# A change to a kernel

A Trainium2 kernel in Tile. Each change is traced through the code before it is run; then its result is given, and at the end why.

## The inputs

The reference program's inputs, by name, type and shape:

~~~text
L0_attn_x: float32 [16, 512, 128]
L0_attn_k1: float32 [16, 128]
L0_attn_k2: float32 [16, 128]
L0_attn_k3: float32 [16, 128]
L0_attn_a1: float32 [16, 64, 1]
L0_attn_a2: float32 [16, 64, 1]
L0_attn_b1: float32 [16, 64, 1]
L0_attn_b2: float32 [16, 64, 1]
L0_attn_c: float32 [16, 64, 1]
L0_attn_value_weight: float32 [16, 128, 64]
L0_attn_output_weight: float32 [16, 128, 64]
L0_ffn_Wr: float32 [128, 8]
L0_ffn_br: float32 [8]
L0_ffn_W1: float32 [8, 128, 256]
L0_ffn_b1: float32 [8, 256]
L0_ffn_W2: float32 [8, 256, 128]
L0_ffn_b2: float32 [8, 128]
L1_attn_Wqkv: float32 [384, 128]
L1_attn_Wout: float32 [128, 128]
L1_attn_Wpos: float32 [16, 4]
L1_attn_coeffs: float32 [4, 101]
L1_ffn_gate_w: float32 [8, 128]
L1_ffn_shared_gate: float32 [256, 128]
L1_ffn_shared_up: float32 [256, 128]
L1_ffn_shared_down: float32 [128, 256]
L1_ffn_r_gate: float32 [8, 256, 128]
L1_ffn_r_up: float32 [8, 256, 128]
L1_ffn_r_down: float32 [8, 128, 256]
~~~

## The kernel

This version passes the check below. Lines that stand in the diff are not repeated here, as marked.

~~~python
from contextlib import ExitStack
import numpy as np
import concourse.bass as bass
import concourse.tile as tile
from concourse import mybir
from concourse._compat import with_exitstack
# ... lines 7 to 12 stand in the diff
P = 128
B, N, W = 16, 512, 128
NT = N // P
H0, A0, P0 = 16, 64, 64
HA = H0 * A0
E0, F0 = 8, 256
H1, D1 = 16, 8
NG = 4
NFILT, NTAPS, RES = 4, 101, 64
# ... lines 22 to 27 stand in the diff
TWOPI_HI = 6.28125
TWOPI_LO = 0.0019353071795864769
PI_BELOW = 3.1415925
ROUND = 1.5 * 2.0**23
@with_exitstack
def block_kernel(ctx: ExitStack, tc: tile.TileContext, d, out: bass.AP):
    nc = tc.nc
    cp = ctx.enter_context(tc.tile_pool(name="const", bufs=1))
    dp = ctx.enter_context(tc.tile_pool(name="dram", bufs=1, space=bass.MemoryType.DRAM))
    ps = ctx.enter_context(tc.tile_pool(name="ps", bufs=3, space=bass.MemoryType.PSUM))
    psa = ctx.enter_context(tc.tile_pool(name="psa", bufs=2, space=bass.MemoryType.PSUM))
    def pair(name):
        return ps.tile([P, 2, N], F32, tag="pair", name=name)
    def bank(name):
        return psa.tile([P, N], F32, tag="one", name=name)
    def load(name, shape, src=None, pool=cp):
        t = pool.tile(shape, F32, tag=name, name=name)
        nc.sync.dma_start(t, d[name] if src is None else src)
        return t
    ident = cp.tile([P, P], F32, tag="ident", name="ident")
    make_identity(nc, ident)
    ones = cp.tile([P, P], F32, tag="ones", name="ones")
    nc.gpsimd.memset(ones, 1.0)
    tri = cp.tile([P, P], F32, tag="tri", name="tri")
    nc.gpsimd.affine_select(
# ... lines 53 to 58 stand in the diff
    for i in range(2):
        v = cp.tile([P, NT, H1 * VW + 32 - VW], F32, tag=f"vaug{i}", name=f"vaug{i}")
        nc.gpsimd.memset(v, 0.0)
        for t in range(NT):
            nc.gpsimd.memset(
                v[:, t, : H1 * VW].rearrange("p (h c) -> p h c", c=VW)[:, :, D1:], 1.0
            )
        vaug.append(v)
        m = cp.tile([P, NT, P], F32, tag=f"mpad{i}", name=f"mpad{i}")
        nc.gpsimd.memset(m, 0.0)
        mpad.append(m)
    p1 = cp.tile([P, NT, H0], F32, tag="p1", name="p1")
    p2e = cp.tile([P, NT, H0], F32, tag="p2e", name="p2e")
    bias = cp.tile([P, H1, BIASW], F32, tag="bias", name="bias")
    bias16 = bias.bitcast(BF16)
    ident16 = cp.tile([P, P], BF16, tag="ident16", name="ident16")
    nc.vector.tensor_copy(ident16, ident)
    def clip(dst, src):
        nc.vector.tensor_scalar(dst, src, -20.0, 20.0, ALU.max, ALU.min)
    with tc.tile_pool(name="setup", bufs=1) as sp:
        ab = load("ab", [P, 4, 8], pool=sp)
        lin = load("lin", [P, N], d["lin"].partition_broadcast(P), pool=sp)
        cblk = load("cblk", [P, 8, H0], pool=sp)
        taps = load("taps", [NTAPS, NFILT], pool=sp)
        fir = load("fir", [NTAPS, RES], pool=sp)
        wpos = load("wpos", [NFILT, H1], pool=sp)
        dist = load("dist", [RES, 2 * N], pool=sp)
        k3 = load("k3", [P, 3 * H0])
        vw = load("vw", [P, HA])
        ow = load("ow", [P, HA // P, W])
# ... lines 89 to 107 stand in the diff
            for half in range(2):
                arg = sp.tile([P, 4, N], F32, tag="arg", name=f"arg{which}{half}", bufs=2)
                for c in range(4):
                    j = 4 * half + c
                    nc.vector.tensor_scalar(
                        arg[:, c, :], lin, ab[:, which, j : j + 1],
                        ab[:, 2 + which, j : j + 1], ALU.mult, ALU.add,
                    )
                turns = sp.tile([P, 4, N], F32, tag="turns", name=f"turns{which}{half}")
                nc.vector.tensor_scalar(turns, arg, INV2PI, ROUND, ALU.mult, ALU.add)
                nc.vector.tensor_scalar(turns, turns, ROUND, None, ALU.subtract)
                for part in (TWOPI_HI, TWOPI_LO):
                    nc.vector.scalar_tensor_tensor(
                        arg, turns, -part, arg, ALU.mult, ALU.add
                    )
                nc.vector.tensor_scalar(arg, arg, -PI_BELOW, PI_BELOW, ALU.max, ALU.min)
                sn = sp.tile([P, 4, N], F32, tag="sn", name=f"sn{which}{half}", bufs=2)
                nc.scalar.activation(sn, arg, AF.Sin)
                sines.append(sn)
            for t in range(NT):
                for j in range(8):
                    nc.tensor.matmul(
                        acc[:, t * H0 : (t + 1) * H0],
                        sines[j // 4][:, j % 4, t * P : (t + 1) * P],
                        cblk[:, j, :],
                        start=(j == 0), stop=(j == 7),
                    )
            av = acc[:, : NT * H0].rearrange("p (t h) -> p t h", h=H0)
            if which == 0:
                nc.vector.tensor_copy(p1, av)
            else:
                clip(p2e, av)
                nc.scalar.activation(p2e, p2e, AF.Exp)
        t1 = bank("fir_ps")
        nc.tensor.matmul(t1[:NFILT, :RES], taps, fir, start=True, stop=True)
        s1 = sp.tile([NFILT, RES], F32, tag="s1", name="s1")
        nc.vector.tensor_copy(s1, t1[:NFILT, :RES])
        t2 = bank("mix_ps")
        nc.tensor.matmul(t2[:RES, :H1], s1, wpos, start=True, stop=True)
        s2 = sp.tile([RES, H1], F32, tag="s2", name="s2")
        nc.vector.tensor_copy(s2, t2[:RES, :H1])
        s3 = sp.tile([H1, 2 * N], F32, tag="s3", name="s3")
        for half in range(2):
            t3 = bank(f"dist_ps{half}")
            nc.tensor.matmul(
                t3[:H1, :], s2, dist[:, half * N : (half + 1) * N], start=True, stop=True
            )
            nc.vector.tensor_copy(s3[:, half * N : (half + 1) * N], t3[:H1, :])
        line = dp.tile([H1, 2 * N], F32, tag="line", name="line")
        nc.sync.dma_start(line, s3)
        flip = sp.tile([P, P], F32, tag="flip", name="flip")
        nc.gpsimd.affine_select(
            out=flip, in_=ones, compare_op=ALU.is_equal, fill=0.0, base=1 - P,
            pattern=[[1, P]], channel_multiplier=1,
        )
        for h in range(H1):
            slid = sp.tile([P, BIASW], F32, tag="slid", name=f"slid{h}", bufs=3)
            nc.sync.dma_start(
                slid,
                bass.AP(line.tensor, line.offset + h * 2 * N, [[1, P], [1, BIASW]]),
            )
            for half in range(2):
                cut = slice(half * BIASW // 2, (half + 1) * BIASW // 2)
                t4 = bank(f"turn_ps{h}_{half}")
                nc.tensor.matmul(
                    t4[:, : BIASW // 2], flip, slid[:, cut], start=True, stop=True
                )
                nc.vector.tensor_copy(bias[:, h, cut], t4[:, : BIASW // 2])
    wp = ctx.enter_context(tc.tile_pool(name="work", bufs=2))
# ... lines 177 to 183 stand in the diff
    def tok(ap):
        return ap.rearrange("p (t w) -> p t w", w=W)
    def col(t):
        return slice(t * P, (t + 1) * P)
    def layernorm(x, name):
        st = small("st", f"st_{name}", NT, 6)
        mv = small("mv", f"mv_{name}", NT, 2)
        for t in range(NT):
            nc.vector.bn_stats(st[:, t, :], x[:, t, :])
            nc.vector.bn_aggr(mv[:, t, :], st[:, t, :])
        rs = small("rs", f"rs_{name}", NT)
        nc.gpsimd.tensor_scalar(rs, mv[:, :, 1], EPS, None, ALU.add)
        nc.gpsimd.tensor_tensor(rs, rs, mhalf, ALU.pow)
        for t in range(NT):
            nc.vector.tensor_scalar(
                x[:, t, :], x[:, t, :], mv[:, t, 0:1], rs[:, t : t + 1],
                ALU.subtract, ALU.mult,
            )
    def transposed(x, name):
# ... lines 203 to 229 stand in the diff
        for t in range(NT):
            nc.tensor.matmul(scv[:, t, :], xt[:, col(t)], k3, start=True, stop=True)
        ex = small("ex", f"ex_{b}", NT, 48)
        nc.vector.tensor_tensor(ex[:, :, :H0], scv[:, :, :H0], p1, ALU.add)
        nc.vector.tensor_copy(ex[:, :, H0:], scv[:, :, H0:])
        clip(ex, ex)
        nc.scalar.activation(ex, ex, AF.Exp)
        e, dg, xg = ex[:, :, :H0], ex[:, :, H0 : 2 * H0], ex[:, :, 2 * H0 :]
        ce = bank(f"ce_{b}")
        cev = ce[:, : NT * H0].rearrange("p (t h) -> p t h", h=H0)
        for t in range(NT):
            for s in range(t + 1):
                nc.tensor.matmul(
                    cev[:, t, :], tri if s == t else ones, e[:, s, :],
                    start=(s == 0), stop=(s == t),
                )
        gg = small("gg", f"gg_{b}", NT, H0)
        nc.vector.tensor_tensor(gg, p2e, xg, ALU.mult)
        den = small("den", f"den_{b}", NT, H0)
        nc.vector.tensor_tensor(den, cev, gg, ALU.mult)
        nc.vector.tensor_tensor(den, den, dg, ALU.add)
        nc.vector.reciprocal(den, den)
        nc.vector.tensor_tensor(gg, gg, den, ALU.mult)
        own = small("own", f"own_{b}", NT, H0)
        nc.vector.reciprocal(own, e)
        nc.vector.tensor_tensor(own, own, dg, ALU.mult)
        nc.vector.tensor_tensor(own, own, den, ALU.mult)
        y = bank(f"y0_{b}")
        carry = None
        def heads(s, t):
            return s[:, t, :].unsqueeze(2).to_broadcast([P, H0, A0])
        def split(s):
            return s.rearrange("p f (h a) -> p (f h) a", a=A0)
        def sums(t):
            nonlocal carry
            n = f"{b}_{t}"
            pv = pair(f"pv_{n}")
            for hf in range(2):
                nc.tensor.matmul(
                    pv[:, hf, :], xt[:, col(t)], vw[:, hf * N : (hf + 1) * N],
                    start=True, stop=True,
                )
            ev = wide2("w2", f"ev_{n}")
            nc.vector.tensor_tensor(split(ev), split(pv), heads(e, t), ALU.mult)
            cum = pair(f"cum_{n}")
            for hf in range(2):
                nc.tensor.matmul(cum[:, hf, :], tri, ev[:, hf, :], start=True, stop=(t == 0))
                if t:
                    nc.tensor.matmul(
                        cum[:, hf, :], ones, carry[:, hf, :], start=False, stop=True
                    )
            if t == 0:
                carry = ev
            elif t == 1:
                s = wide2("carry", f"carry_{n}", 1)
                nc.gpsimd.tensor_tensor(s, carry, ev, ALU.add)
                carry = s
            elif t == 2:
                nc.gpsimd.tensor_tensor(carry, carry, ev, ALU.add)
            self_ = wide2("w2", f"self_{n}")
            nc.gpsimd.tensor_tensor(split(self_), split(ev), heads(own, t), ALU.mult)
            return cum, self_
        def mixed(t, cum, self_):
            n = f"{b}_{t}"
            o = wide2("w2", f"o0_{n}")
            nc.vector.tensor_tensor(split(o), split(cum), heads(gg, t), ALU.mult)
            nc.vector.tensor_tensor(o, o, self_, ALU.add)
            po = pair(f"po_{n}")
            for hf in range(2):
                for c in range(4):
                    nc.tensor.transpose(po[:, hf, col(c)], o[:, hf, col(c)], ident)
            ot = wide2("w2", f"ot0_{n}")
            nc.scalar.copy(ot, po)
            for hf in range(2):
                for c in range(4):
                    nc.tensor.matmul(
                        y[:, col(t)], ot[:, hf, col(c)], ow[:, 4 * hf + c, :],
                        start=(hf == 0 and c == 0), stop=(hf == 1 and c == 3),
# ... lines 308 to 365 stand in the diff
        pv = bank(f"pv1_{b}")
        for t in range(NT):
            nc.tensor.matmul(pv[:, col(t)], xt[:, col(t)], wv, start=True, stop=True)
        nc.scalar.copy(
# ... lines 370 to 376 stand in the diff
            nc.tensor.matmul(pq[:, 0, :], wq[:, g, :], xt, start=True, stop=True)
            nc.tensor.matmul(pq[:, 1, :], wk[:, g, :], xt, start=True, stop=True)
            q = wide("q", f"q_{n}")
            nc.scalar.activation(q, pq[:, 0, :], AF.Copy, scale=D1 ** -0.5)
            k = wide("k", f"k_{n}")
            nc.scalar.activation(k, pq[:, 1, :], AF.Identity, bias=kone)
            qr = wp.tile([P, N], BF16, tag="qr", name=f"qr_{n}")
            nc.scalar.copy(qr, q)
            kr = wp.tile([P, N], BF16, tag="kr", name=f"kr_{n}")
            nc.scalar.copy(kr, k)
            return q, k, qr, kr
        def maxima(g, it, qr, kr):
            u = (NT - 1 - it) * P
            top = mpad[g % 2].rearrange("p t (j c) -> p t j c", c=32)[:, it, :, D1]
            for jp in range(2):
                s = pair(f"s_{b}_{g}_{it}_{jp}")
                for i in range(2):
                    nc.tensor.matmul(
                        s[:, i, :], ident16, bias16[:, 4 * g + 2 * jp + i, 2 * u + 1 : 2 * (u + N) : 2],
                        start=True, stop=False,
                    )
                for i in range(2):
                    r = slice(64 * jp + 32 * i, 64 * jp + 32 * i + 32)
                    nc.tensor.matmul(
                        s[:, i, :], qr[r, col(it)], kr[r, :], start=False, stop=True
                    )
                nc.vector.tensor_reduce(
                    top[:, 2 * jp : 2 * jp + 2], s, AX.X, ALU.max, negate=True
                )
        def shifted(g, q):
            pm = bank(f"pm_{b}_{g}")
            for it in range(NT):
                nc.tensor.transpose(pm[:, col(it)], mpad[g % 2][:, it, :], ident)
            nc.vector.tensor_tensor(q, q, pm, ALU.add)
        def weighted(g, jt, q, k, acc):
            u = (NT - 1 - jt) * P
            s = [pair(f"st_{b}_{g}_{jt}_{jp}") for jp in range(2)]
            for jp in (1, 0):
                for i in range(2):
                    r = slice(64 * jp + 32 * i, 64 * jp + 32 * i + 32)
                    nc.tensor.matmul(
                        s[jp][:, i, :], k[r, col(jt)], q[r, :], start=True, stop=True
                    )
            p = []
            for jp in range(2):
                h = 4 * g + 2 * jp
                p.append(wide2("w2", f"p_{b}_{g}_{jt}_{jp}"))
                nc.vector.tensor_tensor(p[jp], s[jp], bias[:, h : h + 2, u : u + N], ALU.add)
                nc.scalar.activation(p[jp], p[jp], AF.Exp)
            for j in range(4):
                h = 4 * g + j
                nc.tensor.matmul(
                    acc[32 * j : 32 * j + 32, :], va[:, jt, h * VW : h * VW + 32],
                    p[j // 2][:, j % 2, :],
                    start=(jt == 0), stop=(jt == NT - 1),
                )
        def normalised(g, acc):
# ... lines 434 to 440 stand in the diff
            rc = small("rc", f"rc_{n}", NT, 4)
            nc.vector.reciprocal(rc, puv[:, :, :, D1])
            nc.vector.tensor_tensor(
                o[:, :, 32 * g : 32 * g + 32].rearrange("p t (j c) -> p t j c", c=D1),
                puv[:, :, :, :D1],
                rc.unsqueeze(3).to_broadcast([P, NT, 4, D1]),
                ALU.mult,
            )
# ... lines 449 to 454 stand in the diff
            acc = bank(f"av_{b}_{g}")
            for t in range(NT):
# ... lines 457 to 462 stand in the diff
        ot = transposed(o, f"o1_{b}")
        y = bank(f"y1_{b}")
# ... lines 465 to 520 stand in the diff
    return t.reshape(W, NG, P)
def _layouts(v):
    pre0, pre1 = "L0_attn_", "L1_attn_"
    f0, f1 = "L0_ffn_", "L1_ffn_"
    x = v[pre0 + "x"]
    wqkv = v[pre1 + "Wqkv"]
    cblk = np.zeros((2, P0, 8, H0), np.float32)
    b2 = np.zeros((NT, 32, NT, W), np.float32)
    for t in range(NT):
        b2[t, :E0, t] = v[f0 + "b2"]
    for h in range(H0):
        cblk[h % 2, :, h // 2, h] = v[pre0 + "c"][h, :, 0]
    ramp = np.linspace(0.0, 1.0, RES, dtype=np.float32)
    fir = np.zeros((NTAPS, RES), np.float32)
    for t in range(RES):
        fir[t, t:] = ramp[: RES - t]
    away = np.abs(np.arange(2 * N) - (N - 1)).astype(np.float32) / np.float32(N - 1)
    at = np.clip(np.round(away * np.float32(RES - 1)).astype(np.int32), 0, RES - 1)
    dist = (np.arange(RES)[:, None] == at[None, :]).astype(np.float32)
    kone = np.zeros((NG, 32, 1), np.float32)
    kone[:, D1] = 1.0
    def up(routed, shared):
        return np.concatenate([routed, shared[None]]).transpose(2, 0, 1)
    down = np.concatenate([v[f1 + "r_down"], v[f1 + "shared_down"][None]])
    return {
        "x": x.reshape(B * N, W),
        "xt": x.reshape(B * N, W).T,
        "ab": np.stack(
            [v[pre0 + k].reshape(8, P).T for k in ("a1", "a2", "b1", "b2")], axis=1
        ),
        "lin": np.linspace(0.0, 1.0, N, dtype=np.float32),
        "cblk": cblk.reshape(P, 8, H0),
        "k3": np.concatenate([v[pre0 + k] for k in ("k1", "k2", "k3")]).T,
        "vw": v[pre0 + "value_weight"].transpose(1, 0, 2).reshape(W, HA),
        "ow": v[pre0 + "output_weight"].transpose(0, 2, 1).reshape(HA // P, P, W).transpose(1, 0, 2),
        "taps": v[pre1 + "coeffs"].T,
        "fir": fir,
        "wpos": v[pre1 + "Wpos"].T,
        "dist": dist,
        "wr": v[f0 + "Wr"],
        "br": v[f0 + "br"],
        "rev": np.arange(E0, 0, -1).astype(np.float32),
        "w1": v[f0 + "W1"].transpose(1, 0, 2),
        "b1": v[f0 + "b1"].reshape(2 * E0, P).T,
        "w2": v[f0 + "W2"].reshape(2 * E0, P, W).transpose(1, 0, 2),
        "b2": b2.reshape(P, NT, W),
        "wq": _pad_heads(wqkv[:W]),
        "wk": _pad_heads(wqkv[W : 2 * W]),
        "wv": wqkv[2 * W :].T,
        "wo": v[pre1 + "Wout"].T,
        "kone": kone.reshape(P, 1),
        "gw": v[f1 + "gate_w"].T,
        "wg": up(v[f1 + "r_gate"], v[f1 + "shared_gate"]),
        "wu": up(v[f1 + "r_up"], v[f1 + "shared_up"]),
        "wd": down.transpose(0, 2, 1).reshape(NC1, P, W).transpose(1, 0, 2),
    }
def kernel(**inputs):
    import concourse.bacc as bacc
    from concourse.bass_utils import run_bass_kernel_spmd
    arrays = _layouts({k: np.asarray(v) for k, v in inputs.items()})
    arrays = {k: np.ascontiguousarray(a) for k, a in arrays.items()}
    nc = bacc.Bacc("TRN2", target_bir_lowering=False, num_devices=1)
    d = {
        k: nc.dram_tensor(f"in_{k}", a.shape, F32, kind="ExternalInput").ap()
        for k, a in arrays.items()
    }
    out = nc.dram_tensor("out", (B, N, W), F32, kind="ExternalOutput").ap()
    with tile.TileContext(nc) as tc:
        block_kernel(tc, d, out)
    r = run_bass_kernel_spmd(nc, [{f"in_{k}": a for k, a in arrays.items()}], core_ids=[0])
    return r.results[0]["out"]
~~~

## The check

Each version is built for the chip and then run in the instruction-level simulator with its race detector on. The run must end, and the outputs must be finite and agree with the reference within bounds. A version can fail by a data race, a semaphore race, a deadlock, NaN or inf, wrong values, a read of memory that it has not written, or a refusal by the build. The simulator fills memory that was never written with NaN and refuses most reads of bytes that still belong to an earlier tile. Tile gives a tile its slot at its first write; tiles of one tag take their slots in the order in which the code first writes them, while other ready work may be reordered; a deadlock over slots is found when the kernel is built.

## Change 1, to the kernel above

~~~diff
--- before.py
+++ after.py
@@ -7,6 +7,7 @@
 from concourse.masks import make_identity
 F32 = mybir.dt.float32
 BF16 = mybir.dt.bfloat16
+I32 = mybir.dt.int32
 AF = mybir.ActivationFunctionType
 ALU = mybir.AluOpType
 AX = mybir.AxisListType
@@ -22,6 +23,11 @@
 E1, F1 = 8, 256
 NC1 = 2 * (E1 + 1)
 BIASW = N + (NT - 1) * P
+CHUNKS = (4, 4, 4, 4)
+CT = 4 * NT
+SLOTS = CT + 7
+ROW0 = 2 * F0 + 2 + W
+ROW1 = 3 * F1
 VW = 9
 EPS = 1e-5
 INV2PI = 0.15915494309189535
@@ -53,6 +59,27 @@
         out=tri, in_=ones, compare_op=ALU.is_ge, fill=0.0, base=0,
         pattern=[[1, P]], channel_multiplier=-1,
     )
+    stri = cp.tile([P, P], F32, tag="stri", name="stri")
+    nc.gpsimd.affine_select(
+        out=stri, in_=ones, compare_op=ALU.is_ge, fill=0.0, base=-1,
+        pattern=[[1, P]], channel_multiplier=-1,
+    )
+    fresh = cp.tile([P, E0, CT], F32, tag="fresh", name="fresh")
+    nc.gpsimd.memset(fresh, 1.0)
+    nc.gpsimd.memset(fresh[:, :, 0:1], 0.0)
+    siota = cp.tile([P, SLOTS], F32, tag="siota", name="siota")
+    nc.gpsimd.iota(
+        siota, [[1, SLOTS]], base=0, channel_multiplier=0,
+        allow_small_or_imprecise_dtypes=True,
+    )
+    rowof = []
+    for n_exp in (E0, E1 + 1):
+        r = cp.tile([P, 1], F32, tag=f"rowof{n_exp}", name=f"rowof{n_exp}")
+        nc.gpsimd.iota(
+            r, [[0, 1]], base=0, channel_multiplier=n_exp,
+            allow_small_or_imprecise_dtypes=True,
+        )
+        rowof.append(r)
     mhalf = cp.tile([P, NT], F32, tag="mhalf", name="mhalf")
     nc.gpsimd.memset(mhalf, -0.5)
     vaug, mpad = [], []
@@ -89,19 +116,45 @@
         wr = load("wr", [P, E0])
         br = load("br", [P, E0], d["br"].partition_broadcast(P))
         rev = load("rev", [P, E0], d["rev"].partition_broadcast(P))
-        w1 = load("w1", [P, E0, F0])
-        b1 = load("b1", [P, 2 * E0])
-        w2 = load("w2", [P, 2 * E0, W])
-        b2 = load("b2", [P, NT, W])
         wq = load("wq", [P, NG, P])
         wk = load("wk", [P, NG, P])
         wv = load("wv", [P, W])
         wo = load("wo", [P, W])
         kone = load("kone", [P, 1])
         gw = load("gw", [P, E1])
-        wg = load("wg", [P, E1 + 1, F1])
-        wu = load("wu", [P, E1 + 1, F1])
-        wd = load("wd", [P, NC1, W])
+        wg = load("wg", [P, F1], d["wg"][:, E1, :])
+        wu = load("wu", [P, F1], d["wu"][:, E1, :])
+        wd = load("wd", [P, 2, W], d["wd"][:, 2 * E1 :, :])
+        tab0 = dp.tile([P, E0, ROW0], F32, tag="tab0", name="tab0")
+        nc.sync.dma_start(tab0[:, :, :F0], d["w1"])
+        nc.sync.dma_start(
+            tab0[:, :, F0 : 2 * F0], d["w2"].rearrange("p (e c) w -> p e (c w)", c=2)
+        )
+        nc.sync.dma_start(
+            tab0[:, :, 2 * F0 : 2 * F0 + 2], d["b1"].rearrange("p (e c) -> p e c", c=2)
+        )
+        nc.sync.dma_start(
+            tab0[:, :, 2 * F0 + 2 :], d["b2"][:E0, 0, :].partition_broadcast(P)
+        )
+        tab1 = dp.tile([P, E1 + 1, ROW1], F32, tag="tab1", name="tab1")
+        nc.sync.dma_start(tab1[:, :, :F1], d["wg"])
+        nc.sync.dma_start(tab1[:, :, F1 : 2 * F1], d["wu"])
+        nc.sync.dma_start(
+            tab1[:, :, 2 * F1 :], d["wd"].rearrange("p (e c) w -> p e (c w)", c=2)
+        )
+        zero = sp.tile([P, SLOTS, W], F32, tag="zero", name="zero")
+        nc.gpsimd.memset(zero, 0.0)
+        tokens, results = [], []
+        for which in range(2):
+            for c, ns in enumerate(CHUNKS):
+                shape = [(ns * NT + 7) * P, W]
+                name = f"{which}_{c}"
+                t = dp.tile(shape, F32, tag=f"tokens{name}", name=f"tokens{name}")
+                nc.sync.dma_start(
+                    t.rearrange("(s p) w -> p s w", p=P), zero[:, : ns * NT + 7, :]
+                )
+                tokens.append(t)
+                results.append(dp.tile(shape, F32, tag=f"results{name}", name=f"results{name}"))
         for which in range(2):
             acc = bank(f"phase{which}")
             sines = []
@@ -177,7 +230,7 @@
     sm = ctx.enter_context(tc.tile_pool(name="small", bufs=2))
     def wide(tag, name, bufs=2):
         return wp.tile([P, N], F32, tag=tag, name=name, bufs=bufs)
-    def wide2(tag, name, bufs=9, dtype=F32):
+    def wide2(tag, name, bufs=8, dtype=F32):
         return wp.tile([P, 2, N], dtype, tag=tag, name=name, bufs=bufs)
     def small(tag, name, *shape):
         return sm.tile([P, *shape], F32, tag=tag, name=name)
@@ -203,27 +256,113 @@
         pt = bank(f"pt_{name}")
         for t in range(NT):
             nc.tensor.transpose(pt[:, col(t)], x[:, t, :], ident)
-        xt = wide("xt", f"xt_{name}", 4)
+        xt = wide("w1", f"xt_{name}", 11)
         nc.scalar.copy(xt, pt)
         return xt
-    def one_hot(lg, name):
-        m = small("m", f"m_{name}", NT)
+    def run(name, *shape, dtype=F32):
+        return sm.tile([P, *shape], dtype, tag="run", name=name, bufs=9)
+    def route(lg, which, c):
+        nt = CHUNKS[c] * NT
+        ns = nt + 7
+        n = f"{which}_{c}"
+        def wider(ap, *shape):
+            return ap.to_broadcast([P, *shape])
+        m = sm.tile([P, nt], F32, tag="m", name=f"m_{n}")
         nc.vector.tensor_reduce(m, lg, AX.X, ALU.max)
-        oh = small("oh", f"oh_{name}", NT, 32)
-        nc.gpsimd.memset(oh, 0.0)
-        at = oh[:, :, :E0]
+        oh = run(f"oh_{n}", nt, E0)
+        nc.vector.tensor_tensor(oh, lg, wider(m.unsqueeze(2), nt, E0), ALU.is_equal)
+        nc.vector.tensor_tensor(oh, oh, wider(rev.unsqueeze(1), nt, E0), ALU.mult)
+        f = sm.tile([P, nt], F32, tag="f", name=f"f_{n}")
+        nc.vector.tensor_reduce(f, oh, AX.X, ALU.max)
+        nc.vector.tensor_tensor(oh, oh, wider(f.unsqueeze(2), nt, E0), ALU.is_equal)
+        rank = bank(f"rank_{n}")
+        flat = oh.rearrange("p t e -> p (t e)")
+        nc.tensor.matmul(rank[:, : nt * E0], stri, flat, start=True, stop=True)
+        nc.tensor.matmul(
+            rank[:, 256 : 256 + nt * E0], ones, flat, start=True, stop=True
+        )
+        cnt = run(f"cnt_{n}", E0, nt)
+        nc.vector.tensor_copy(
+            cnt, rank[:, 256 : 256 + nt * E0].rearrange("p (t e) -> p e t", e=E0)
+        )
+        upto = run(f"upto_{n}", E0, nt)
+        nc.vector.tensor_tensor_scan(
+            upto.rearrange("p e t -> p (e t)"),
+            fresh[:, :, :nt].rearrange("p e t -> p (e t)") if nt == CT else
+            fresh[:, :, :nt],
+            cnt.rearrange("p e t -> p (e t)"), 0.0, ALU.mult, ALU.add,
+        )
+        size = sm.tile([P, E0], F32, tag="size", name=f"size_{n}")
+        nc.vector.tensor_scalar(
+            size, upto[:, :, nt - 1], 63.5, 1.0 / P, ALU.add, ALU.mult
+        )
+        nc.vector.tensor_scalar(size, size, ROUND, None, ALU.add)
+        nc.vector.tensor_scalar(size, size, ROUND, None, ALU.subtract)
+        end = sm.tile([P, E0], F32, tag="end", name=f"end_{n}")
+        nc.vector.tensor_tensor_scan(end, ones[:, :E0], size, 0.0, ALU.mult, ALU.add)
+        past = sm.tile([P, ns, E0], F32, tag="past", name=f"past_{n}", bufs=1)
         nc.vector.tensor_tensor(
-            at, lg, m.unsqueeze(2).to_broadcast([P, NT, E0]), ALU.is_equal
-        )
+            past, wider(siota[:, :ns].unsqueeze(2), ns, E0),
+            wider(end.unsqueeze(1), ns, E0), ALU.is_ge,
+        )
+        of = sm.tile([P, ns], F32, tag="of", name=f"of_{n}")
+        nc.vector.tensor_reduce(of, past, AX.X, ALU.add)
+        nc.vector.tensor_scalar(
+            of, of, float(E0 - 1), rowof[which][:, 0:1], ALU.min, ALU.add
+        )
+        rows = sm.tile([P, ns], I32, tag="rows", name=f"rows_{n}")
+        nc.vector.tensor_copy(rows, of)
+        nc.vector.tensor_tensor(end, end, size, ALU.subtract)
+        nc.vector.tensor_scalar(end, end, float(P), None, ALU.mult)
+        nc.vector.tensor_tensor(upto, upto, cnt, ALU.subtract)
+        nc.vector.tensor_tensor(upto, upto, wider(end.unsqueeze(2), E0, nt), ALU.add)
+        at = run(f"at_{n}", nt, E0)
         nc.vector.tensor_tensor(
-            at, at, rev.unsqueeze(1).to_broadcast([P, NT, E0]), ALU.mult
-        )
-        f = small("f", f"f_{name}", NT)
-        nc.vector.tensor_reduce(f, at, AX.X, ALU.max)
-        nc.vector.tensor_tensor(
-            at, at, f.unsqueeze(2).to_broadcast([P, NT, E0]), ALU.is_equal
-        )
-        return m, oh
+            at, rank[:, : nt * E0].rearrange("p (t e) -> p t e", e=E0),
+            upto.rearrange("p e t -> p t e"), ALU.add,
+        )
+        nc.vector.tensor_tensor(at, at, oh, ALU.mult)
+        nc.vector.tensor_reduce(f, at, AX.X, ALU.add)
+        place = sm.tile([P, nt], I32, tag="place", name=f"place_{n}", bufs=3)
+        nc.vector.tensor_copy(place, f)
+        return m, place, rows
+    def indirect(out=None, to=None, in_=None, of=None):
+        nc.gpsimd.indirect_dma_start(
+            out, bass.IndirectOffsetOnAxis(to, 0) if to is not None else None,
+            in_, bass.IndirectOffsetOnAxis(of, 0) if of is not None else None,
+        )
+    def slots(which, c, rows, width, table, expert):
+        ns = CHUNKS[c] * NT + 7
+        src, dst = (
+            t[len(CHUNKS) * which + c].rearrange("(s p) w -> p s w", p=P)
+            for t in (tokens, results)
+        )
+        for s0 in range(0, ns, 4):
+            k = min(4, ns - s0)
+            n = f"{which}_{c}_{s0}"
+            xq = wp.tile([P, NT, W], F32, tag="w1", name=f"xq_{n}", bufs=11)
+            nc.sync.dma_start(xq[:, :k, :], src[:, s0 : s0 + k, :])
+            ws = []
+            for s in range(s0, s0 + k):
+                w = wp.tile([P, ROW1], F32, tag="ws", name=f"ws_{which}_{c}_{s}", bufs=6)
+                indirect(out=w[:, :width], in_=table, of=rows[:, s : s + 1])
+                ws.append(w)
+            pt = bank(f"pts_{n}")
+            for s in range(k):
+                nc.tensor.transpose(pt[:, col(s)], xq[:, s, :], ident)
+            xqt = wide("w1", f"xqt_{n}", 11)
+            nc.scalar.copy(xqt[:, : k * P], pt[:, : k * P])
+            yield
+            yq = wp.tile([P, NT, W], F32, tag="w1", name=f"yq_{n}", bufs=11)
+            yield from expert(k, xqt, ws, yq, n)
+            nc.sync.dma_start(dst[:, s0 : s0 + k, :], yq[:, :k, :])
+    def down(py, k, h, ws, off):
+        for s in range(k):
+            for c in range(2):
+                nc.tensor.matmul(
+                    py[:, col(s)], h[:, c, col(s)], ws[s][:, off + c * W : off + (c + 1) * W],
+                    start=(c == 0), stop=(c == 1),
+                )
     def attention0(b, x, xt):
         sc = bank(f"sc_{b}")
         scv = sc[:, : NT * 48].rearrange("p (t k) -> p t k", k=48)
@@ -308,58 +447,66 @@
                     )
         ahead = sums(0)
         for t in range(NT):
+            yield
             now, ahead = ahead, sums(t + 1) if t + 1 < NT else None
+            yield
             mixed(t, *now)
         nc.vector.tensor_tensor(x, x, tok(y), ALU.add)
-    def mixture0(b, x):
-        xt = transposed(x, f"m0_{b}")
-        lg = bank(f"lg0_{b}")
-        lgv = lg[:, : NT * E0].rearrange("p (t e) -> p t e", e=E0)
-        for t in range(NT):
-            nc.tensor.matmul(lgv[:, t, :], xt[:, col(t)], wr, start=True, stop=True)
-        l = small("l", f"l_{b}", NT, E0)
-        nc.vector.tensor_tensor(l, lgv, br.unsqueeze(1).to_broadcast([P, NT, E0]), ALU.add)
-        m, oh = one_hot(l, f"m0_{b}")
+    def mixture0(c, xs, lg):
+        n = f"m0_{c}"
+        m, place, rows = route(lg, 0, c)
+        nt = CHUNKS[c] * NT
+        for i, x in enumerate(xs):
+            for t in range(NT):
+                indirect(
+                    out=tokens[c], to=place[:, NT * i + t : NT * i + t + 1], in_=x[:, t, :]
+                )
+            yield
+        ex = run(f"l_{n}", nt, E0)
         nc.vector.tensor_tensor(
-            l, l, m.unsqueeze(2).to_broadcast([P, NT, E0]), ALU.subtract
-        )
-        nc.scalar.activation(l, l, AF.Exp)
-        pm = small("pm", f"pm_{b}", NT)
-        nc.vector.tensor_reduce(pm, l, AX.X, ALU.add)
-        nc.vector.reciprocal(pm, pm)
-        nc.vector.tensor_tensor(
-            oh[:, :, :E0], oh[:, :, :E0], pm.unsqueeze(2).to_broadcast([P, NT, E0]), ALU.mult
-        )
-        pt = bank(f"oht_{b}")
-        nc.tensor.transpose(pt[:, :P], oh.rearrange("p t e -> p (t e)"), ident)
-        oht = sm.tile([P, P], F32, tag="oht", name=f"ohts_{b}", bufs=1)
-        nc.scalar.copy(oht, pt[:, :P])
-        pb = bank(f"pb_{b}")
-        nc.tensor.matmul(pb, oht, b2.rearrange("p t w -> p (t w)"), start=True, stop=True)
-        nc.vector.tensor_tensor(x, x, tok(pb), ALU.add)
-        for ex in range(E0):
-            h = wide2("w2", f"h0_{b}_{ex}")
-            ph = pair(f"ph_{b}_{ex}")
-            for c in range(2):
-                nc.tensor.matmul(ph[:, c, :], w1[:, ex, col(c)], xt, start=True, stop=True)
-                nc.scalar.activation(
-                    h[:, c, :], ph[:, c, :], AF.Relu, bias=b1[:, 2 * ex + c : 2 * ex + c + 1]
-                )
-            pick(x, h, w2, ex, oh, f"{b}_{ex}")
-    def pick(x, h, wd_, ex, oh, n):
-        py = bank(f"py_{n}")
-        for t in range(NT):
-            for c in range(2):
-                nc.tensor.matmul(
-                    py[:, col(t)], h[:, c, col(t)], wd_[:, 2 * ex + c, :],
-                    start=(c == 0), stop=(c == 1),
-                )
-        for t in range(NT):
-            nc.vector.scalar_tensor_tensor(
-                x[:, t, :], py[:, col(t)],
-                0.5 if oh is None else oh[:, t, ex : ex + 1],
-                x[:, t, :], ALU.mult, ALU.add,
-            )
+            ex, lg, m.unsqueeze(2).to_broadcast([P, nt, E0]), ALU.subtract
+        )
+        nc.scalar.activation(ex, ex, AF.Exp)
+        nc.vector.tensor_reduce(m, ex, AX.X, ALU.add)
+        nc.vector.reciprocal(m, m)
+        yield
+        def expert(k, xqt, ws, yq, n):
+            ph = pair(f"ph_{n}")
+            for s in range(k):
+                for f in range(2):
+                    nc.tensor.matmul(
+                        ph[:, f, col(s)], ws[s][:, col(f)], xqt[:, col(s)],
+                        start=True, stop=True,
+                    )
+            h = wide2("w2", f"h0_{n}")
+            for s in range(k):
+                for f in range(2):
+                    nc.scalar.activation(
+                        h[:, f, col(s)], ph[:, f, col(s)], AF.Relu,
+                        bias=ws[s][:, 2 * F0 + f : 2 * F0 + f + 1],
+                    )
+            yield
+            py = bank(f"py_{n}")
+            down(py, k, h, ws, F0)
+            for s in range(k):
+                nc.vector.tensor_tensor(
+                    yq[:, s, :], py[:, col(s)], ws[s][:, 2 * F0 + 2 : ROW0], ALU.add
+                )
+            yield
+        yield from slots(0, c, rows, ROW0, tab0.rearrange("p e r -> (p e) r"), expert)
+        for i, x in enumerate(xs):
+            yg = wp.tile([P, NT, W], F32, tag="w1", name=f"yg_{n}_{i}", bufs=11)
+            for t in range(NT):
+                indirect(
+                    out=yg[:, t, :], in_=results[c], of=place[:, NT * i + t : NT * i + t + 1]
+                )
+            for t in range(NT):
+                nc.vector.scalar_tensor_tensor(
+                    x[:, t, :], yg[:, t, :], m[:, NT * i + t : NT * i + t + 1],
+                    x[:, t, :], ALU.mult, ALU.add,
+                )
+            layernorm(x, f"1_{c}_{i}")
+            yield
     def attention1(b, x):
         xt = transposed(x, f"a1_{b}")
         va = vaug[b % 2]
@@ -370,7 +517,7 @@
             va[:, :, : H1 * VW].rearrange("p t (h c) -> p t h c", c=VW)[:, :, :, :D1],
             pv.rearrange("p (t h c) -> p t h c", t=NT, c=D1),
         )
-        o = wp.tile([P, NT, W], F32, tag="mid", name=f"o1_{b}", bufs=1)
+        o = wp.tile([P, NT, W], F32, tag="w1", name=f"o1_{b}", bufs=11)
         def queries(g):
             n = f"{b}_{g}"
             pq = pair(f"pq_{n}")
@@ -434,7 +581,7 @@
             n = f"{b}_{g}"
             us = wide("us", f"us_{n}", 1)
             nc.scalar.copy(us, acc)
-            pu = bank(f"pu_{n}")
+            pu = acc
             for it in range(NT):
                 nc.tensor.transpose(pu[:, col(it)], us[:, col(it)], ident)
             puv = pu.rearrange("p (t j c) -> p t j c", j=4, c=32)
@@ -449,6 +596,7 @@
         ahead = queries(0)
         for it in range(NT):
             maxima(0, it, *ahead[2:])
+            yield
         shifted(0, ahead[0])
         for g in range(NG):
             now, ahead = ahead, queries(g + 1) if g + 1 < NG else None
@@ -457,6 +605,7 @@
                 weighted(g, t, *now[:2], acc)
                 if ahead:
                     maxima(g + 1, t, *ahead[2:])
+                yield
             if ahead:
                 shifted(g + 1, ahead[0])
             normalised(g, acc)
@@ -465,56 +614,129 @@
         for t in range(NT):
             nc.tensor.matmul(y[:, col(t)], ot[:, col(t)], wo, start=True, stop=True)
         nc.vector.tensor_tensor(x, x, tok(y), ALU.add)
-    def mixture1(b, x):
-        xt = transposed(x, f"m1_{b}")
-        lg = bank(f"lg1_{b}")
-        lgv = lg[:, : NT * E1].rearrange("p (t e) -> p t e", e=E1)
-        for t in range(NT):
-            nc.tensor.matmul(lgv[:, t, :], xt[:, col(t)], gw, start=True, stop=True)
-        l = small("l", f"l1_{b}", NT, E1)
-        nc.vector.tensor_copy(l, lgv)
-        m, oh = one_hot(l, f"m1_{b}")
-        nc.vector.tensor_scalar(oh, oh, 0.5, None, ALU.mult)
+    def swiglu(pg, pu, k, name):
+        h = wide2("w2", f"h1_{name}")
+        w = slice(0, k * P)
+        nc.scalar.activation(h[:, :, w], pg[:, :, w], AF.Tanh, scale=0.5)
+        nc.vector.scalar_tensor_tensor(
+            h[:, :, w], h[:, :, w], 1.0, pg[:, :, w], ALU.add, ALU.mult
+        )
+        nc.vector.tensor_tensor(h[:, :, w], h[:, :, w], pu[:, :, w], ALU.mult)
+        return h
+    def mixture1(c, b0, xs, lg):
+        n = f"m1_{c}"
+        m, place, rows = route(lg, 1, c)
         nc.scalar.activation(m, m, AF.Tanh, scale=0.5)
         nc.vector.tensor_scalar(m, m, 0.5, 0.5, ALU.mult, ALU.add)
-        xs = wp.tile([P, NT, W], F32, tag="mid", name=f"xs_{b}", bufs=1)
-        for t in range(NT):
-            nc.vector.tensor_scalar(xs[:, t, :], x[:, t, :], m[:, t : t + 1], None, ALU.mult)
-        xst = transposed(xs, f"xs_{b}")
-        for ex in (E1, *range(E1)):
-            src = xt if ex == E1 else xst
-            h = wide2("w2", f"h1_{b}_{ex}")
-            pg = pair(f"pg_{b}_{ex}")
-            pu = pair(f"pup_{b}_{ex}")
-            for c in range(2):
-                nc.tensor.matmul(pg[:, c, :], wg[:, ex, col(c)], src, start=True, stop=True)
-            for c in range(2):
-                nc.tensor.matmul(pu[:, c, :], wu[:, ex, col(c)], src, start=True, stop=True)
-            th = wide2("w2", f"th_{b}_{ex}")
-            nc.scalar.activation(th, pg, AF.Tanh, scale=0.5)
-            nc.vector.scalar_tensor_tensor(th, th, 1.0, pg, ALU.add, ALU.mult)
-            nc.vector.tensor_tensor(h, th, pu, ALU.mult)
-            pick(x, h, wd, ex, None if ex == E1 else oh, f"1_{b}_{ex}")
+        for i, x in enumerate(xs):
+            scaled = wp.tile([P, NT, W], F32, tag="w1", name=f"xs_{n}_{i}", bufs=11)
+            nc.gpsimd.tensor_tensor(
+                scaled, x,
+                m[:, NT * i : NT * i + NT].unsqueeze(2).to_broadcast([P, NT, W]), ALU.mult,
+            )
+            for t in range(NT):
+                indirect(
+                    out=tokens[len(CHUNKS) + c],
+                    to=place[:, NT * i + t : NT * i + t + 1], in_=scaled[:, t, :],
+                )
+            yield
+        for i, x in enumerate(xs):
+            xt = transposed(x, f"{n}_{i}")
+            pg, pu = pair(f"pg_{n}_{i}"), pair(f"pu_{n}_{i}")
+            for w, ph in ((wg, pg), (wu, pu)):
+                for f in range(2):
+                    nc.tensor.matmul(ph[:, f, :], w[:, col(f)], xt, start=True, stop=True)
+            h = swiglu(pg, pu, NT, f"{n}_{i}")
+            yield
+            py = bank(f"pys_{n}_{i}")
+            for t in range(NT):
+                for f in range(2):
+                    nc.tensor.matmul(
+                        py[:, col(t)], h[:, f, col(t)], wd[:, f, :],
+                        start=(f == 0), stop=(f == 1),
+                    )
+            nc.vector.scalar_tensor_tensor(x, tok(py), 0.5, x, ALU.mult, ALU.add)
+            yield
+        def expert(k, xqt, ws, yq, n):
+            pg, pu = pair(f"pg_{n}"), pair(f"pu_{n}")
+            for off, ph in ((0, pg), (F1, pu)):
+                for s in range(k):
+                    for f in range(2):
+                        nc.tensor.matmul(
+                            ph[:, f, col(s)], ws[s][:, off + f * P : off + (f + 1) * P],
+                            xqt[:, col(s)], start=True, stop=True,
+                        )
+            h = swiglu(pg, pu, k, n)
+            yield
+            py = bank(f"py_{n}")
+            down(py, k, h, ws, 2 * F1)
+            nc.scalar.activation(yq[:, :k, :], tok(py)[:, :k, :], AF.Copy, scale=0.5)
+            yield
+        yield from slots(1, c, rows, ROW1, tab1.rearrange("p e r -> (p e) r"), expert)
+        for i, x in enumerate(xs):
+            yg = wp.tile([P, NT, W], F32, tag="w1", name=f"yg_{n}_{i}", bufs=11)
+            for t in range(NT):
+                indirect(
+                    out=yg[:, t, :], in_=results[len(CHUNKS) + c],
+                    of=place[:, NT * i + t : NT * i + t + 1],
+                )
+            nc.vector.tensor_tensor(x, x, yg, ALU.add)
+            layernorm(x, f"3_{c}_{i}")
+            nc.sync.dma_start(xout[b0 + i], x)
+            yield
     xin = d["x"].rearrange("(b t p) w -> b p t w", t=NT, p=P)
     xout = out.rearrange("b (t p) w -> b p t w", p=P)
-    def fetch(b):
-        xt = wide("xt", f"xt0_{b}", 4)
-        nc.sync.dma_start(xt, d["xt"][:, b * N : (b + 1) * N])
-        x = wp.tile([P, NT, W], F32, tag="x", name=f"x_{b}", bufs=3)
-        nc.sync.dma_start(x, xin[b])
-        return x, xt
-    ahead = fetch(0)
-    for b in range(B):
-        (x, xt), ahead = ahead, fetch(b + 1) if b + 1 < B else None
-        attention0(b, x, xt)
-        layernorm(x, f"0_{b}")
-        mixture0(b, x)
-        layernorm(x, f"1_{b}")
-        attention1(b, x)
-        layernorm(x, f"2_{b}")
-        mixture1(b, x)
-        layernorm(x, f"3_{b}")
-        nc.sync.dma_start(xout[b], x)
+    def logits(x, w, dst, name):
+        xt = transposed(x, name)
+        lg = bank(f"lg_{name}")
+        lgv = lg[:, : NT * E0].rearrange("p (t e) -> p t e", e=E0)
+        for t in range(NT):
+            nc.tensor.matmul(lgv[:, t, :], xt[:, col(t)], w, start=True, stop=True)
+        if w is wr:
+            nc.vector.tensor_tensor(
+                dst, lgv, br.unsqueeze(1).to_broadcast([P, NT, E0]), ALU.add
+            )
+        else:
+            nc.vector.tensor_copy(dst, lgv)
+    def first(c, b0, xs):
+        lg = sm.tile([P, CHUNKS[c] * NT, E0], F32, tag="lg", name=f"lg0_{c}", bufs=3)
+        for i in range(CHUNKS[c]):
+            b = b0 + i
+            xt = wide("w1", f"xt0_{b}", 11)
+            nc.sync.dma_start(xt, d["xt"][:, b * N : (b + 1) * N])
+            x = wp.tile([P, NT, W], F32, tag="x", name=f"x_{b}", bufs=12)
+            nc.sync.dma_start(x, xin[b])
+            xs.append(x)
+            yield from attention0(b, x, xt)
+            layernorm(x, f"0_{b}")
+            logits(x, wr, lg[:, NT * i : NT * i + NT, :], f"l0_{b}")
+            yield
+        yield from mixture0(c, xs, lg)
+    def second(c, b0, xs, lg):
+        for i, x in enumerate(xs):
+            yield from attention1(b0 + i, x)
+            layernorm(x, f"2_{b0 + i}")
+            logits(x, gw, lg[:, NT * i : NT * i + NT, :], f"l1_{b0 + i}")
+            yield
+    def steps(*parts):
+        for part in parts:
+            yield from part
+    starts = [sum(CHUNKS[:c]) for c in range(len(CHUNKS))]
+    held = [[] for _ in CHUNKS]
+    for _ in first(0, 0, held[0]):
+        pass
+    beside = []
+    for c, b0 in enumerate(starts):
+        lg = sm.tile([P, CHUNKS[c] * NT, E1], F32, tag="lg", name=f"lg1_{c}", bufs=3)
+        if c + 1 < len(CHUNKS):
+            beside.append(first(c + 1, starts[c + 1], held[c + 1]))
+        for _ in steps(*beside):
+            pass
+        for _ in second(c, b0, held[c], lg):
+            pass
+        beside = [mixture1(c, b0, held[c], lg)]
+    for _ in steps(*beside):
+        pass
 def _pad_heads(w):
     t = np.zeros((W, H1, 32), np.float32)
     t[:, :, :D1] = w.T.reshape(W, H1, D1)
~~~

### Trace

1. The diff, in order.
- Constants: `CHUNKS=(4,4,4,4)`, `CT=16`, `SLOTS=23`, `ROW0=642`, `ROW1=768`, `I32`.
- New const tiles: `stri`, `fresh`, `siota`, `rowof8`, `rowof9`.
- The expert weights leave SBUF; DRAM `tab0` and `tab1` hold them. `wg`, `wu`, `wd` keep only the shared expert.
- Eight DRAM `tokens` tiles, zeroed from `zero`, and eight `results` tiles.
- `w2` goes from 9 to 8 slots. Tags `xt` and `mid` become `w1` with 11; `ws` has 6, `x` 12, `run` 9, `place` 3, `lg` 3.
- `one_hot` becomes `route`; `indirect`, `slots` and `down` are new; both mixtures are rewritten.
- `pu = acc` replaces a bank; the driver becomes generators.

2. Shared weights. `d["wg"][:, E1, :]` gives [128,256]. `d["wd"][:, 2 * E1 :, :]` takes chunks 16 and 17 of 18, giving [128,2,128]. `up` and `down` in `_layouts` put the shared expert last, so index 8 is right.

3. Table columns. `tab0`: w1 at 0..255, w2 at 256..511, b1 at 512..513, b2 at 514..641; the sum is 642 = `ROW0`, so every column is written. `b2` has row t*32+e, so `d["b2"][:E0, 0, :]` is t=0 and holds all eight biases. `b1` column 2e+c becomes (e c). The expert reads `col(f)`, bias `2 * F0 + f`, `down(..., F0)` and `2 * F0 + 2 : ROW0`; these agree. `tab1` has 256+256+256 = 768, read at 0, `F1` and `2 * F1`. Only `w[:, :width]` is filled for which=0; does any read pass 642? The highest is `ROW0`, so none does.

4. Table rows. After "(p e) r", row p*8+e or p*9+e. `rowof` is n_exp*p, and `of` adds min(count,7). The largest are 127*8+7=1023 and 127*9+7=1150, below 1024 and 1152. In bounds.

5. `stri`: value -1 - p + i >= 0, so 1 where i > p. As lhsT, output m sums k < m: an exclusive rank. `rank` columns 0..127 get it and 256..383 get counts; 384 <= 512, one bank. Does the second `start=True` harm the first result? The Trainium skill's PSUM page says `first_mm` clears bits over the bank, not data, and the first group is already complete. Closed.

6. Scan: `upto` is [e,t] flat, `fresh` is 0 at t=0 and 1 elsewhere, so each expert restarts. nt=16=`CT`, so only the rearranged branch runs, and both operands are [P,128].

7. Rounding. n=0: 63.5/128=0.496 → 0; n=1: 0.504 → 1; n=128: 1.496 → 1; n=129: 1.504 → 2. The `ROUND` add and subtract are separate stored instructions in fp32. The sum of ceilings over 2048 tokens and 8 experts is at most 16+7=23=`SLOTS`. `end` is inclusive; `siota >= end` summed gives the expert of a slot; unused slots clamp to 7. `end - size` times 128 is the start row; plus exclusive `upto`, plus rank, gives distinct rows below 2944. Each destination index is unique, as the skill's DMA page requires of an indirect scatter.

8. VectorE operands: `at` takes one PSUM input (`rank`) and one SBUF (`upto`). `swiglu` takes `h` with `pg`, then `h` with `pu`: one PSUM each. `yq` adds `py` to `ws`. No GpSimd operation names PSUM: `scaled` reads `x` and `m`, both SBUF. Indirect DMAs go between SBUF and DRAM only.

9. Unwritten memory. ns=23 gives groups s0=0,4,...,16 with k=4 and s0=20 with k=3. At k=3, `pt[:, : k * P]`, `xqt`, `ph`, `h[:, :, w]`, `yq[:, :k, :]` are all limited to k. Is relu's `h` read wider? `down` loops `range(k)`; no. All 23 slots of `dst` are stored before gathering. Padding rows of `tokens` are zero through `zero[:, : ns * NT + 7, :]` (there ns is 4, so 23).

10. DRAM order: zero store, scatter, `src` load, `dst` store, gather all name the same pool tile, `tokens[4*which+c]` or `results[...]`. The appends run which 0 c 0..3, then which 1, so indices match. Tile tracks those accesses and supplies the waits; queue order is not relied on.

11. Driver. `for _ in first(0,...)` runs chunk 0. At c=0: `first(1)`, then `second(0)`, then `mixture1(0)` is queued. At c=1: `mixture1(0)`, `first(2)`, `second(1)`. At c=3: `mixture1(2)`, then `second(3)`; afterwards `mixture1(3)`. Generators run one after another, so interleaving adds no live set. Live `x`: 8 in c=0, with four more allowed by 12 slots. Each is released after its `xout` store.

12. `lg` with 3 slots: first writes lg0_0, lg0_1, lg1_0, lg0_2, lg1_1. lg1_0 is created early but takes its slot at its first write. lg0_2 reuses lg0_0, whose last reader is in `mixture0(0)`, earlier code. `place`: 0_0, 0_1, 1_0, 0_2; 0_0 is finished by then. `m` with 2 slots lasts to the end of one mixture only. `run`: five per mixture, nine slots. No cycle.

13. `ws`: six slots, four per group. The third fetch of the next group waits for a weight of this group, released by this group's `down` and bias reads, whose inputs were issued earlier. No earlier instruction needs the later fetch. `w1`: a group needs xq, xqt, yq; attention1 needs xt, `o`, `ot`; 11 suffices. `w2`: `attention0` holds ev, self, next ev, next self, o, ot: six of eight.

14. PSUM: 3*2+2=8 banks, unchanged. `acc` stays live while `shifted` takes `pm`: two of two. Formerly `pu` took a further bank; now the transposes write `acc` after `nc.scalar.copy(us, acc)`. Could they overwrite data before it is copied? They read `us`, which that copy writes, so the data dependency orders them. All 128 partitions and 512 columns are rewritten, then read by `puv`. `y` in `attention0` is one held bank, leaving one spare.

15. Space, approximate: const 57 KiB; work is w2 32, w1 22, x 24, ws 18, q/k 8, qr/kr 4, carry 4, us 2; small under 15. About 186 KiB against 208. The setup pool, with `zero` at 11.5 KiB, closes before the work pool opens. Room remains.

16. Arithmetic: `m` becomes 1/sum exp(l-max), the probability of the chosen expert; `x += yg*m` includes b2 as before. In mixture 1 `scaled` is written before the shared update of `x`; 0.5 is applied in `yq` and in the shared line. Agreement with the earlier formulas.

17. The riskiest access is the scatter into `tokens` followed by the slot load and the gather; `place` bounded by 23*128 and the stores over all `ns` close it. What the print cannot settle is the acceptance of the `tensor_tensor_scan`, `iota` and indirect calls by the builder. No fault is found; the forecast is a pass.

Verdict before the run: it passes the check (chance of passing: 81 in 100).

### Result

The version was refused by the build.

~~~text
ValueError: Not enough space for pool "small" with 11.09375 kb per partition, max_allocated=0 in MemoryType.SB. There was 8.8125 kb per partition left
  Pool allocated at kernel.py:230
  line 811, in kernel: block_kernel(tc, d, out)
~~~

## Trying a fix

The message says that the pool "small" needs 11.09375 kb per partition and finds 8.8125, so it is short by 2.28125. The tags of `wp` add up to about 114 KiB: `w2` 32, `x` 24, `w1` 22, `ws` 18, the rest 18. With 85.03125 for constants and the 8.8125 left, that makes 207.84375, so step 15's limit of about 208 was the room this build had, and its 57 for constants was too low. The change raised `x` from 3 slots to 12, at 2 KiB each. The repair has to free at least 2.28125 KiB without starving a live set. The driver finishes `mixture1(c-1)` before `first(c+1)`, so only chunks c and c+1 are held: eight `x` tiles. Ten slots keep two spare and free 4 KiB.

~~~diff
--- before.py
+++ after.py
@@ -705,5 +705,5 @@
             xt = wide("w1", f"xt0_{b}", 11)
             nc.sync.dma_start(xt, d["xt"][:, b * N : (b + 1) * N])
-            x = wp.tile([P, NT, W], F32, tag="x", name=f"x_{b}", bufs=12)
+            x = wp.tile([P, NT, W], F32, tag="x", name=f"x_{b}", bufs=10)
             nc.sync.dma_start(x, xin[b])
             xs.append(x)
~~~

The room left becomes 12.8125 kb against 11.09375, so "small" fits with about 1.7 to spare. Tile `x_10` waits for `x_0`, whose last use, the store to `xout`, stands in `mixture1(0)`, before `first(2)`; `x_14` likewise waits for `x_4` of chunk 1, so no cycle arises. The main risk is a second fault hidden by the refusal, in the indirect transfers, the scan or the slots of other tags. Chance of passing: 80 in 100.

The patched version passed the check.

The run confirms that 4 KiB is enough and that no second fault stood behind the refusal; the patched version was not run on a chip. The patch cures the overflow and adds no instruction. It gives up two spare `x` slots, so fewer fetches can run ahead. With const at 85.03125, the room is 207.84375 KiB. Other places with slack are likely `ws` and `w1`.

## Why change 1 failed

The pools that are open together must fit in the room that the build leaves; the rule and the room come from the message, and the Trainium skill's SBUF page gives about 208 KiB usable. What protected these lines before was a smaller total: the passing kernel's three pools came to about 201 KiB. The change moved about 41 KiB net out of const, but `work` grew from 70 to 114 and `small` by more than 5.

On a chip. The build refuses this version, so no program exists and nothing reaches a chip.

The trace in hindsight. Step 15 went wrong: "About 186 KiB against 208." Its `work` items do add to 114 KiB, but const was put at 57 where the tiles give 85.03125, and small was put at "under 15". The real demand, 210.125 KiB, is higher than the trace's figure and does not fit.

The unchecked assumption was that const takes 57 KiB. The ceiling of about 208 KiB stood in step 15 before the run. What the print also gave is that the change adds nearly 9 KiB to the one total then known to fit; `tag="x", name=f"x_{b}", bufs=12` and the six slots of `ws` were the warning. Step 17 then listed only builder calls as open and left space out.

Step 11's own count of 8 live `x` tiles against 12 slots already showed the slack that the patched version uses. Step 12's "five per mixture" for `run` holds for mixture 0 only; mixture 1 takes four, which does not bear on the refusal.

To carry over. When a change trades resident weights for many rotating buffers, sum every tag as slots times padded bytes, const included, and compare the total with the about 208 KiB usable and with that of the version known to build.
